# A change to a kernel

A Trainium2 kernel in raw Bass. Each change is traced through the code before it is run; then its result is given, and at the end why.

## The inputs

From the reference program:

~~~python
kernel_name = 'mk_decoder_postln_d1_seqx_r4_9c2466'
~~~

The reference program's inputs, by name, type and shape:

~~~text
x: float32 [4, 512, 512]
ctx_1024: float32 [4, 512, 256]
L0_attn_Wq: float32 [512, 512]
L0_attn_bq: float32 [512]
L0_attn_Wk: float32 [512, 512]
L0_attn_bk: float32 [512]
L0_attn_Wv: float32 [512, 512]
L0_attn_bv: float32 [512]
L0_attn_Wo: float32 [512, 512]
L0_attn_bo: float32 [512]
L0_xattn_Wq: float32 [128, 256]
L0_xattn_bq: float32 [128]
L0_xattn_Wk: float32 [128, 256]
L0_xattn_bk: float32 [128]
L0_ffn_w_gate: float32 [2048, 512]
L0_ffn_w_up: float32 [2048, 512]
L0_ffn_w_down: float32 [512, 2048]
~~~

## The kernel

This version passes the check below. Parts that the changes do not touch are left out, as marked.

~~~python
from contextlib import ExitStack
import numpy as np
import concourse.bass as bass
from concourse import mybir
F32 = mybir.dt.float32
F32R = mybir.dt.float32r
ALU = mybir.AluOpType
ACT = mybir.ActivationFunctionType
AX = mybir.AxisListType
P = 128
B, S, E = 4, 512, 512
H, D = 16, 32
CTX, DK = 256, 128
HID = 2048
ST = S // P
KT = E // P
CT = CTX // P
G = H // 4
TILES = 16
PROBS = 4
SLOTS = G * TILES
HT = HID // P
EPS = 1e-5
MASKED = -1e30
LAG = 3
ROW = (3, 2, 0, 1)
SWAP = [i ^ 1 for i in range(32)]
FIRST = TILES + 3
PLAN = {("r", 0): 21, ("v", 2): 22, ("t", 2): 27, ("q", 3): 27, ("k", 3): 31, ("v", 3): 35, ("r", 1): 39,
        ("t", 3): 41, ("q", 4): 47, ("k", 4): 51, ("r", 2): 55, ("v", 4): 56, ("t", 4): 61, ("q", 5): 61,
        ("k", 5): 65, ("r", 3): 69, ("v", 5): 70, ("t", 5): 75, ("q", 6): 75, ("k", 6): 79}
SPLIT_X = (39, 40, 41, 42)
OUTPUT = {73: 0, 75: 1, 77: 2, 79: 3}
def plan(turn):
    if turn == "first":
        return {(kind, g - G): t - SLOTS for (kind, g), t in PLAN.items() if t >= SLOTS and kind != "r"}
    return {(kind, g): t for (kind, g), t in PLAN.items() if turn == "loop" or g < G}
def halves(turn, later):
    keys = [(("q", 1), PLAN["q", G + 1] - SLOTS)] + list(plan("first").items()) + list(plan("loop").items())
    keys = [((kind, g), t + later) for (kind, g), t in keys if kind in "qk" and (turn != "last" or g < G)]
    return [(key, t) for key, t in keys if t in span(turn)]
def span(turn):
    return range(FIRST) if turn == "first" else range(FIRST, FIRST + SLOTS)
class Count:
    def __init__(self, sem, per, base=0):
        self.sem, self.per, self.base = sem, per, base
    def at(self, b, k):
        return b * self.per + (self.base + k)
def passed(eng, b, count):
    if not isinstance(b, int):
        eng.sem_inc(count.sem, 1)
def attention_phase(nc, ctx, d, x1_dram):
    def sb(name, shape, dt=F32):
        return ctx.enter_context(nc.sbuf_tensor(name, shape, dt))
    def sem(name, per=0, base=0):
        return Count(ctx.enter_context(nc.semaphore(name)), per, base)
    w_hi = sb("w_hi", [P, 3 * G, KT, P], F32R)
    w_lo = sb("w_lo", [P, 3 * G, KT, P], F32R)
    wo_hi = sb("wo_hi", [P, KT, E], F32R)
    wo_lo = sb("wo_lo", [P, KT, E], F32R)
    x_raw = sb("x_raw", [P, KT, S])
    xT_hi = sb("xT_hi", [P, KT, S], F32R)
    xT_lo = sb("xT_lo", [P, KT, S], F32R)
    res = sb("res", [P, ST, E])
    qs = sb("qs", [P, 2, 4, S], F32R)
    ks = sb("ks", [P, 2, 4, S], F32R)
    raw = sb("raw", [P, 2, S])
    swp = sb("swp", [P, S])
    rot = sb("rot", [P, S])
    qk_hi = sb("qk_hi", [P, 2, S], F32R)
    qk_lo = sb("qk_lo", [P, 2, S], F32R)
    vT = sb("vT", [P, S])
    vg = sb("vg", [P, 2, ST, P])
    prob = sb("prob", [P, PROBS, S])
    pT = sb("pT", [P, 4, 10 * P])
    nmax = sb("nmax", [P, 2, TILES])
    rsum = sb("rsum", [P, 2, ST, 4])
    rrec = sb("rrec", [P, TILES])
    rb = sb("rb", [P, ST, 4, D])
    o = sb("heads", [P, S])
    oT_hi = sb("oT_hi", [P, G, S], F32R)
    oT_lo = sb("oT_lo", [P, G, S], F32R)
    cos = sb("cos", [P, S])
    sin = sb("sin", [P, S])
    mask = sb("mask", [P, S])
    ident = sb("ident", [P, P])
    bcol = sb("bcol", [P, 3 * G])
    bo = sb("bo", [P, E])
    stats = sb("stats", [P, ST, 6])
    mv = sb("mv", [P, ST, 2])
    rstd = sb("rstd", [P, ST])
    veps = sb("veps", [P, ST])
    mhalf = sb("mhalf", [P, 1])
    def w_stage(c):
        if c < G - 1:
            return pT[:].rearrange("p h n -> p (h n)")[:, 3 * KT * P * c:3 * KT * P * (c + 1)]
        return res[:].rearrange("p s e -> p (s e)")[:, 0:3 * KT * P if c < G else KT * E]
    pj = ctx.enter_context(nc.psum_tensor("pj", [P, 2, S], F32))
    ps = ctx.enter_context(nc.psum_tensor("ps", [P, 2, S], F32))
    pa = ctx.enter_context(nc.psum_tensor("pa", [P, S], F32))
    pb = ctx.enter_context(nc.psum_tensor("pb", [P, S], F32))
    pc = ctx.enter_context(nc.psum_tensor("pc", [P, S], F32))
    pv = ctx.enter_context(nc.psum_tensor("pv", [P, S], F32))
    scratch = nc.dram_tensor("qk_scratch", (4 * P, S), F32, kind="Internal").ap()
    WEIGHTED = [(0, 0, 1, 6), (0, 1, 1, 8), (1, 1, 1, 9), (0, 2, 2, 0), (1, 2, 2, 2), (2, 2, 2, 4), (3, 3, 1, 7)]
    const_in = sem("const_in")
    sp_passed, dve_passed, pool_passed = (sem(f"{n}_passed") for n in ("sp", "dve", "pool"))
    w_in = [sem(f"w_in{c}") for c in range(G + 1)]
    w_hi_done, w_lo_done = sem("w_hi_done"), sem("w_lo_done")
    x_in = sem("x_in", 16, 16)
    xhi_done = sem("xhi_done", KT, KT)
    xlo_done = sem("xlo_done", KT, KT)
    pj_full = sem("pj_full", len(PLAN), 10)
    pj_moved = sem("pj_moved", len(PLAN), 10)
    swap_done = sem("swap_done", 2 * G, 2)
    sin_done = sem("sin_done", 2 * G, 2)
    cos_done = sem("cos_done", 2 * G, 2)
    rot_done = sem("rot_done", 2 * G, 2)
    qkhi_done = sem("qkhi_done", 2 * G, 2)
    qklo_done = sem("qklo_done", 2 * G, 2)
    stored = sem("stored", 64 * G, 64)
    stacked = sem("stacked", 128 * G, 128)
    s_done = sem("s_done", SLOTS)
    max_done = sem("max_done", SLOTS)
    exp_done = sem("exp_done", SLOTS)
    t_done = sem("t_done", SLOTS)
    a_moved, b_moved, c_moved = (sem(f"{n}_moved", H) for n in "abc")
    rec_done = sem("rec_done", G)
    rb_done = sem("rb_done", G)
    av_done = sem("av_done", G)
    o_done = sem("o_done", G)
    ohi_done, olo_done = sem("ohi_done", G), sem("olo_done", G)
    wo_done = sem("wo_done", ST)
    res_in = sem("res_in", 16)
    res_done = sem("res_done", ST)
    z_done = sem("z_done", ST)
    stats_done = sem("stats_done", ST)
    mv_done = sem("mv_done", ST)
    rstd_done = sem("rstd_done", ST)
    veps_done = sem("veps_done", ST)
    x1_done = sem("x1_done", ST)
    x1_stored = sem("x1_stored", 16, 16)
    half_done = sem("half_done")
    before = [("q", 0), ("k", 0), ("v", 0), ("t", 0), ("q", 1)] + list(plan("first"))
    USES = {turn: {key: n for n, key in enumerate(plan(turn))} | {key: n - len(before) for n, key in enumerate(before)}
            for turn in ("loop", "last")}
    USES["first"] = USES["loop"]
    def wait_moved(eng, b, turn, kind, g):
        eng.wait_ge(pj_moved.sem, pj_moved.at(b, USES[turn][kind, g] + 1))
    block = ctx.enter_context(nc.Block())
    @block.sync
    def _(sp):
        sp.dma_start(x_raw[:], d["xT"][0:P, :]).then_inc(x_in.sem, 16)
        sp.dma_start(w_stage(0), d["w_qkv"][0:P, :]).then_inc(w_in[0].sem, 16)
        for dst, name in ((bcol, "bcol"), (cos, "cos"), (sin, "sin"), (ident, "ident"), (mask, "mask")):
# ... lines 156 to 162 left out
        def stack(b, g):
            for u in range(2):
                m = 2 * (g - 1) + u
                rows = 2 * u * P
                if g and not u:
                    sp.wait_ge(stacked.sem, stacked.at(b, 128 * (g - 1)))
                    passed(sp, b, sp_passed)
# ... lines 170 to 183 left out
        def turn(b, kind):
            stack(b, 2)
            if kind == "loop":
                sp.wait_ge(xhi_done.sem, xhi_done.at(b, 0))
                passed(sp, b, sp_passed)
                sp.wait_ge(xlo_done.sem, xlo_done.at(b, 0))
                passed(sp, b, sp_passed)
                sp.dma_start(x_raw[:], d["xT"][bass.ts(b + 1, P), :]).then_inc(x_in.sem, 16)
            sp.wait_ge(x1_stored.sem, x1_stored.at(b, 0))
            passed(sp, b, sp_passed)
            sp.dma_start(res[:], d["x"][bass.ts(b, P), :]).then_inc(res_in.sem, 16)
            for g in range(3, G + 2 if kind == "loop" else G):
                stack(b, g)
            sp.wait_ge(x1_done.sem, x1_done.at(b, ST))
# ... lines 198 to 204 left out
        with sp.Fori(0, B - 1) as b:
            turn(b, "loop")
        turn(B - 1, "last")
        sp.wait_ge(x1_stored.sem, x1_stored.at(B - 1, 16))
    @block.tensor
    def _(pe):
        def open_pj(b, turn, key):
            n = USES[turn][key]
            if n >= 2 - len(before):
                pe.wait_ge(pj_moved.sem, pj_moved.at(b, n - 1))
            return n % 2
        def close(mm, count):
            mm.then_inc(count.sem, 1)
        def projection(b, turn, kind, g, k):
            if k == 0:
                open_pj(b, turn, (kind, g))
                if kind == "q" and g in (0, G):
                    pe.wait_ge(xhi_done.sem, xhi_done.at(b, 0 if g < G else KT))
                    pe.wait_ge(xlo_done.sem, xlo_done.at(b, 0 if g < G else KT))
            bank = USES[turn][kind, g] % 2
            tile = 3 * (g % G) + "qkv".index(kind)
            for part, (w, x) in enumerate(((w_hi, xT_hi), (w_lo, xT_hi), (w_hi, xT_lo))):
                mm = pe.matmul(pj[:, bank, :], w[:, tile, k, :], x[:, k, :],
                               start=(part == 0 and k == 0), stop=(part == 2 and k == KT - 1))
            if k == KT - 1:
                close(mm, pj_full)
        def values(b, turn, g):
            bank = open_pj(b, turn, ("t", g))
            wait_moved(pe, b, turn, "v", g)
            for s in range(ST):
                mm = pe.transpose(pj[:, bank, s * P:(s + 1) * P], vT[:, s * P:(s + 1) * P], ident[:])
            close(mm, pj_full)
        def recips(b, turn, g):
            bank = open_pj(b, turn, ("r", g))
            pe.wait_ge(rb_done.sem, rb_done.at(b, g + 1))
            for s in range(ST):
                mm = pe.transpose(pj[:, bank, s * P:(s + 1) * P], rb[:, s, :, :].rearrange("p r d -> p (r d)"), ident[:])
            close(mm, pj_full)
        def scores(b, t):
            g, r, s = t // TILES, t % TILES // ST, ROW[t % ST]
            if t % TILES == 0:
                pe.wait_ge(stacked.sem, stacked.at(b, 128 * g))
            if t >= 2:
                pe.wait_ge(max_done.sem, max_done.at(b, t - 1))
            w = max(2, s + 1) * P
            close(pe.matmul(ps[:, t % 2, 0:w], qs[:, g % 2, r, s * P:(s + 1) * P], ks[:, g % 2, r, 0:w],
                            start=True, stop=True), s_done)
        def transposes(b, t):
            h, s = t // ST, ROW[t % ST]
            pe.wait_ge(exp_done.sem, exp_done.at(b, t + 1))
            if h and s:
                moved = (c_moved, b_moved, a_moved)[s - 1]
                pe.wait_ge(moved.sem, moved.at(b, h))
            for k in range(s + 1):
                dst = (pb, pc, pb, pa)[s]
                c = (k if s else 3) * P
                mm = pe.transpose(dst[:, c:c + P], prob[:, t % PROBS, k * P:(k + 1) * P], ident[:])
            close(mm, t_done)
        def weighted(b, turn, g):
            for moved in (a_moved, b_moved, c_moved):
                pe.wait_ge(moved.sem, moved.at(b, 4 * g + 4))
            wait_moved(pe, b, turn, "t", g)
            if g:
                pe.wait_ge(o_done.sem, o_done.at(b, g))
            for k, s, n, at in WEIGHTED:
                for r in range(4):
                    mm = pe.matmul(pv[D * r:D * r + D, s * P:(s + n) * P], vg[:, g % 2, k, D * r:D * r + D],
                                   pT[:, r, at * P:(at + n) * P], start=(k == 0), stop=(k == s + n - 1),
                                   tile_position=(0, D * r))
            close(mm, av_done)
        def output(b, s, part):
# ... lines 276 to 283 left out
            for k in range(KT // 2 * part, KT // 2 * (part + 1)):
                for p, (w, x) in enumerate(((wo_hi, oT_hi), (wo_lo, oT_hi), (wo_hi, oT_lo))):
                    mm = pe.matmul(pv[:], x[:, k, s * P:(s + 1) * P], w[:, k, :],
                                   start=(p == 0 and k == 0), stop=(p == 2 and k == KT - 1))
            if part:
                close(mm, wo_done)
        def slots(b, turn):
            end = SLOTS if turn == "last" else FIRST + SLOTS
            for t in span(turn):
                if t < end:
                    scores(b, t)
                for (kind, g), first in plan(turn).items():
                    if kind in "qkv" and first <= t < first + 4:
                        projection(b, turn, kind, g, t - first)
                    elif kind == "t" and t == first:
                        values(b, turn, g)
                    elif kind == "r" and t == first:
                        recips(b, turn, g)
                if LAG <= t < end + LAG:
                    transposes(b, t - LAG)
                if turn != "first" and t % TILES == 3 and t // TILES <= G:
                    weighted(b, turn, t // TILES - 1)
                if turn != "first":
                    for part in range(2):
                        if t - part in OUTPUT:
                            output(b, OUTPUT[t - part], part)
        def load_wait(c):
            pe.wait_ge(w_hi_done.sem, c)
            pe.wait_ge(w_lo_done.sem, c)
        load_wait(1)
        for kind in "qkv":
            for k in range(KT):
                projection(0, "first", kind, 0, k)
        pe.wait_ge(const_in.sem, 16 * 6)
        values(0, "first", 0)
        load_wait(2)
        for k in range(KT):
            projection(0, "first", "q", 1, k)
        load_wait(G)
        slots(0, "first")
        with pe.Fori(0, B - 1) as b:
            slots(b, "loop")
        slots(B - 1, "last")
    @block.scalar
    def _(act):
        def w_half(c):
            act.wait_ge(w_in[c].sem, 16)
            dst = w_hi[:, 3 * c:3 * c + 3, :, :] if c < G else wo_hi[:]
            flat = "p a k m -> p (a k m)" if c < G else "p k m -> p (k m)"
            act.copy(dst.rearrange(flat), w_stage(c)).then_inc(w_hi_done.sem, 1)
        def x_half(b, k, first=False):
            if not first and k == 0:
                n = USES["loop"]["v", G - 1]
                act.wait_ge(pj_full.sem, pj_full.at(b, n + 1))
                act.wait_ge(x_in.sem, x_in.at(b, 16))
            act.copy(xT_hi[:, k, :], x_raw[:, k, :]).then_inc(xhi_done.sem, 1)
        def from_pj(b, turn, kind, g):
            n = USES[turn][kind, g]
            act.wait_ge(pj_full.sem, pj_full.at(b, n + 1))
            src = pj[:, n % 2, :]
            if kind in "qk":
                u = "qk".index(kind)
                m = 2 * (g - 1) + u
                if g:
                    act.wait_ge(swap_done.sem, swap_done.at(b, m - 1))
                    act.wait_ge(cos_done.sem, cos_done.at(b, m - 1))
                ins = act.activation(raw[:, u, :], src, ACT.Identity, bias=bcol[:, 3 * (g % G) + u:3 * (g % G) + u + 1])
            elif kind == "v":
                ins = act.activation(vT[:], src, ACT.Identity, bias=bcol[:, 3 * (g % G) + 2:3 * (g % G) + 3])
            elif kind == "t":
                if g >= 2:
                    act.wait_ge(av_done.sem, av_done.at(b, g - 1))
                ins = act.copy(vg[:, g % 2, :, :].rearrange("p s m -> p (s m)"), src)
            else:
                if g:
                    act.wait_ge(olo_done.sem, olo_done.at(b, g))
                ins = act.copy(o[:], src)
            ins.then_inc(pj_moved.sem, 1)
        def qk_half(b, u, g):
            m = 2 * (g - 1) + u
            act.wait_ge(rot_done.sem, rot_done.at(b, m + 1))
            if g:
                act.wait_ge(stored.sem, stored.at(b, 64 * (g - 1)))
            act.copy(qk_hi[:, u, :], rot[:]).then_inc(qkhi_done.sem, 1)
        def exp(b, t):
            g, i, s = t // TILES, t % TILES, ROW[t % ST]
            w = (s + 1) * P
            act.wait_ge(max_done.sem, max_done.at(b, t + 1))
            act.activation(prob[:, t % PROBS, 0:w], prob[:, t % PROBS, 0:w], ACT.Exp, bias=nmax[:, g % 2, i:i + 1], scale=-1.0,
                           accum_out=rsum[:, g % 2, s, i // ST:i // ST + 1]).then_inc(exp_done.sem, 1)
        def move_a(b, h):
            if h >= 4:
                act.wait_ge(av_done.sem, av_done.at(b, h // 4))
            act.wait_ge(t_done.sem, t_done.at(b, ST * h + 1))
            act.copy(pT[:, h % 4, 0:8 * P].rearrange("p (k u m) -> p u k m", u=2, m=P)[:, 1, :, :],
                     pa[:].rearrange("p (k m) -> p k m", m=P)).then_inc(a_moved.sem, 1)
        def o_half(b, g):
            act.wait_ge(o_done.sem, o_done.at(b, g + 1))
            act.copy(oT_hi[:, g, :], o[:]).then_inc(ohi_done.sem, 1)
        def slots(b, turn):
            end = SLOTS if turn == "last" else FIRST + SLOTS
            for t in span(turn):
                if t < end:
                    exp(b, t)
                if t % ST == 0 and ST <= t < end + ST:
                    move_a(b, t // ST - 1)
                for (kind, g), first in plan(turn).items():
                    if t == first + (3 if kind in "qkv" else 0):
                        from_pj(b, turn, kind, g)
                for (kind, g), first in halves(turn, 6):
                    if t == first:
                        qk_half(b, "qk".index(kind), g)
                for g in range(G):
                    if turn != "first" and t == PLAN["r", g] + 2:
                        o_half(b, g)
                if turn == "loop" and t in SPLIT_X:
                    x_half(b, SPLIT_X.index(t))
        act.wait_ge(x_in.sem, 16)
        for k in range(KT):
            x_half(0, k, True)
        w_half(0)
        act.wait_ge(const_in.sem, 16 * 6)
        for u in range(2):
            from_pj(0, "first", "qk"[u], 0)
        w_half(1)
        qk_half(0, 0, 0)
        from_pj(0, "first", "v", 0)
        qk_half(0, 1, 0)
        from_pj(0, "first", "t", 0)
        from_pj(0, "first", "q", 1)
        for c in range(2, G + 1):
            w_half(c)
        slots(0, "first")
        with act.Fori(0, B - 1) as b:
            slots(b, "loop")
        slots(B - 1, "last")
    @block.vector
    def _(dve):
        def w_half(c):
            dve.wait_ge(w_hi_done.sem, c + 1)
            hi, lo = (w_hi[:, 3 * c:3 * c + 3, :, :], w_lo[:, 3 * c:3 * c + 3, :, :]) if c < G else (wo_hi[:], wo_lo[:])
            flat = "p a k m -> p (a k m)" if c < G else "p k m -> p (k m)"
            dve.tensor_tensor(lo.rearrange(flat), w_stage(c), hi.rearrange(flat).bitcast(F32),
                              ALU.subtract).then_inc(w_lo_done.sem, 1)
        def rotate(b, turn, u, g):
            m = 2 * (g - 1) + u
            wait_moved(dve, b, turn, "qk"[u], g)
            if g or u:
                dve.wait_ge(rot_done.sem, rot_done.at(b, m))
            passed(dve, b, dve_passed)
            dve.stream_shuffle(swp[:], raw[:, u, :], SWAP).then_inc(swap_done.sem, 1)
            dve.wait_ge(swap_done.sem, swap_done.at(b, m + 1))
            dve.tensor_tensor(swp[:], swp[:], sin[:], ALU.mult).then_inc(sin_done.sem, 1)
        def row_max(b, t):
            g, i, s = t // TILES, t % TILES, ROW[t % ST]
            w = (s + 1) * P
            dve.wait_ge(s_done.sem, s_done.at(b, t + 1))
            if t >= PROBS:
                dve.wait_ge(t_done.sem, t_done.at(b, t + 1 - PROBS))
            passed(dve, b, dve_passed)
            dve.tensor_tensor_reduce(prob[:, t % PROBS, 0:w], ps[:, t % 2, 0:w], mask[:, S - w:S], -D ** -0.5, 3e38,
                                     ALU.add, ALU.min, accum_out=nmax[:, g % 2, i:i + 1]).then_inc(max_done.sem, 1)
        def move_b(b, h):
            if h >= 4:
                dve.wait_ge(av_done.sem, av_done.at(b, h // 4))
            dve.wait_ge(t_done.sem, t_done.at(b, ST * h + 3))
            dve.tensor_copy(pT[:, h % 4, 0:8 * P].rearrange("p (k u m) -> p u k m", u=2, m=P)[:, 0, :, :],
                            pb[:].rearrange("p (k m) -> p k m", m=P)).then_inc(b_moved.sem, 1)
        def move_c(b, h):
            dve.wait_ge(t_done.sem, t_done.at(b, ST * h + 4))
            dve.tensor_copy(pT[:, h % 4, 8 * P:10 * P], pc[:, 0:2 * P]).then_inc(c_moved.sem, 1)
        def recips(b, g):
            dve.wait_ge(exp_done.sem, exp_done.at(b, TILES * (g + 1)))
            dve.reciprocal(rrec[:], rsum[:, g % 2, :, :].rearrange("p s r -> p (s r)")).then_inc(rec_done.sem, 1)
            dve.wait_ge(rec_done.sem, rec_done.at(b, g + 1))
            dve.tensor_copy(rb[:], rrec[:].rearrange("p (s r) -> p s r", r=4).unsqueeze(3)
                            .to_broadcast([P, ST, 4, D])).then_inc(rb_done.sem, 1)
        def normalize(b, turn, g):
            dve.wait_ge(av_done.sem, av_done.at(b, g + 1))
            wait_moved(dve, b, turn, "r", g)
            dve.tensor_tensor(o[:], pv[:], o[:], ALU.mult).then_inc(o_done.sem, 1)
        def summed(b, s):
            if s == 0:
                dve.wait_ge(res_done.sem, res_done.at(b, ST))
            dve.wait_ge(wo_done.sem, wo_done.at(b, s + 1))
            dve.tensor_tensor(res[:, s, :], pv[:], res[:, s, :], ALU.add).then_inc(z_done.sem, 1)
        def moments(b, s):
            dve.wait_ge(z_done.sem, z_done.at(b, s + 1))
            dve.bn_stats(stats[:, s, :], res[:, s, :]).then_inc(stats_done.sem, 1)
            dve.wait_ge(stats_done.sem, stats_done.at(b, s + 1))
            passed(dve, b, dve_passed)
            dve.bn_aggr(mv[:, s, :], stats[:, s, :]).then_inc(mv_done.sem, 1)
        def layer_norm(b, s):
            dve.wait_ge(rstd_done.sem, rstd_done.at(b, s + 1))
            dve.tensor_scalar(res[:, s, :], res[:, s, :], mv[:, s, 0:1], rstd[:, s:s + 1],
                              ALU.subtract, ALU.mult).then_inc(x1_done.sem, 1)
        def slots(b, turn):
            end = SLOTS if turn == "last" else FIRST + SLOTS
            for t in span(turn):
                if t < end:
                    row_max(b, t)
                if t % ST == 1 and ST <= t < end + ST:
                    move_b(b, t // ST - 1)
                if t % ST == 2 and ST <= t < end + ST:
                    move_c(b, t // ST - 1)
                if turn != "first" and t % TILES == 3 and t // TILES <= G:
                    recips(b, t // TILES - 1)
                for (kind, g), first in halves(turn, 4):
                    if t == first:
                        rotate(b, turn, "qk".index(kind), g)
                if turn == "first":
                    continue
                for g in range(G):
                    if t == PLAN["r", g] + 1:
                        normalize(b, turn, g)
                if t - 1 in OUTPUT:
                    summed(b, OUTPUT[t - 1])
                if t - 2 in OUTPUT:
                    moments(b, OUTPUT[t - 2])
                if t - 4 in OUTPUT:
                    layer_norm(b, OUTPUT[t - 4])
            if turn != "first":
                layer_norm(b, ST - 1)
        w_half(0)
        dve.wait_ge(const_in.sem, 16 * 6)
        rotate(0, "first", 0, 0)
        rotate(0, "first", 1, 0)
        for c in range(1, G + 1):
            w_half(c)
        slots(0, "first")
        with dve.Fori(0, B - 1) as b:
            slots(b, "loop")
        slots(B - 1, "last")
    @block.gpsimd
    def _(pool):
        def x_half(b, k, first=False):
            pool.wait_ge(xhi_done.sem, k + 1 if first else xhi_done.at(b, k + 1))
            pool.tensor_tensor(xT_lo[:, k, :], x_raw[:, k, :], xT_hi[:, k, :].bitcast(F32),
                               ALU.subtract).then_inc(xlo_done.sem, 1)
        def rotate(b, turn, u, g):
            m = 2 * (g - 1) + u
            wait_moved(pool, b, turn, "qk"[u], g)
            if g or u:
                pool.wait_ge(qklo_done.sem, qklo_done.at(b, m))
            pool.tensor_tensor(rot[:], raw[:, u, :], cos[:], ALU.mult).then_inc(cos_done.sem, 1)
            pool.wait_ge(cos_done.sem, cos_done.at(b, m + 1))
            pool.wait_ge(sin_done.sem, sin_done.at(b, m + 1))
            pool.tensor_tensor(rot[:], rot[:], swp[:], ALU.add).then_inc(rot_done.sem, 1)
            pool.wait_ge(qkhi_done.sem, qkhi_done.at(b, m + 1))
            pool.tensor_tensor(qk_lo[:, u, :], rot[:], qk_hi[:, u, :].bitcast(F32),
                               ALU.subtract).then_inc(qklo_done.sem, 1)
        def o_half(b, g):
            pool.wait_ge(ohi_done.sem, ohi_done.at(b, g + 1))
            pool.tensor_tensor(oT_lo[:, g, :], o[:], oT_hi[:, g, :].bitcast(F32),
                               ALU.subtract).then_inc(olo_done.sem, 1)
        def residual(b):
            pool.wait_ge(res_in.sem, res_in.at(b, 16))
            for s in range(ST):
                pool.tensor_tensor(res[:, s, :], res[:, s, :], bo[:], ALU.add).then_inc(res_done.sem, 1)
        def root(b, s):
            pool.wait_ge(mv_done.sem, mv_done.at(b, s + 1))
            passed(pool, b, pool_passed)
            pool.tensor_scalar(veps[:, s:s + 1], mv[:, s, 1:2], EPS, None, ALU.add).then_inc(veps_done.sem, 1)
            pool.wait_ge(veps_done.sem, veps_done.at(b, s + 1))
            pool.tensor_tensor(rstd[:, s:s + 1], veps[:, s:s + 1], mhalf[:], ALU.pow).then_inc(rstd_done.sem, 1)
        def slots(b, turn):
            for t in span(turn):
                for (kind, g), first in halves(turn, 4):
                    if t == first:
                        rotate(b, turn, "qk".index(kind), g)
                if turn == "first":
                    continue
                for g in range(G):
                    if t == PLAN["r", g] + 2:
                        o_half(b, g)
                if turn == "loop" and t in SPLIT_X:
                    x_half(b, SPLIT_X.index(t))
                if t == PLAN["q", G]:
                    residual(b)
                if t - 2 in OUTPUT:
                    root(b, OUTPUT[t - 2])
        pool.memset(mhalf[:], -0.5).then_inc(half_done.sem, 1)
        for k in range(KT):
            x_half(0, k, True)
        pool.wait_ge(const_in.sem, 16 * 6)
        rotate(0, "first", 0, 0)
        rotate(0, "first", 1, 0)
        pool.wait_ge(half_done.sem, 1)
        slots(0, "first")
        with pool.Fori(0, B - 1) as b:
            slots(b, "loop")
        slots(B - 1, "last")
NR = 4
BESIDE = {0: [("ctx", 0)], 1: [("qk", 0)], 2: [("e", 0), ("e", 1)], 3: [("e", 2), ("e", 3)],
          4: [("a", 0), ("a", 1)], 5: [("a", 2), ("a", 3)], 6: [("t", 0), ("t", 1)], 7: [("t", 2), ("t", 3)],
          8: [("m", 0)], 9: [("m", 1)], 10: [("m", 2)], 11: [("m", 3)]}
def feed_forward_phase(nc, ctx, d, x1_dram, out):
    def sb(name, shape, dt=F32):
        return ctx.enter_context(nc.sbuf_tensor(name, shape, dt))
    def sem(name, per=0, base=0):
        return Count(ctx.enter_context(nc.semaphore(name)), per, base)
    f_raw = sb("f_raw", [P, NR, 2 * KT * P + E])
    gu_hi = sb("gu_hi", [P, 2, 2, KT, P], F32R)
    gu_lo = sb("gu_lo", [P, 2, 2, KT, P], F32R)
    dn_hi = sb("dn_hi", [P, 2, E], F32R)
    dn_lo = sb("dn_lo", [P, 2, E], F32R)
    c_raw = sb("c_raw", [P, CT, S])
    c_hi = sb("c_hi", [P, CT, S], F32R)
    c_lo = sb("c_lo", [P, CT, S], F32R)
    p_raw = sb("p_raw", [P, 2, CT, DK])
    p_hi = sb("p_hi", [P, 2, CT, DK], F32R)
    p_lo = sb("p_lo", [P, 2, CT, DK], F32R)
    pbias = sb("pbias", [P, 2])
    qk = sb("cqk", [P, 2, S])
    qk_hi = sb("cqk_hi", [P, 2, S], F32R)
    qk_lo = sb("cqk_lo", [P, 2, S], F32R)
    e = sb("e", [P, KT, S])
    att_hi = sb("att_hi", [P, KT, S], F32R)
    att_lo = sb("att_lo", [P, KT, S], F32R)
    emax = sb("emax", [P, KT])
    nemax = sb("nemax", [P, KT])
    esum = sb("esum", [P, KT])
    erec = sb("erec", [P, KT])
    x = sb("x12", [P, ST, E])
    x1T_hi = sb("x1T_hi", [P, KT, S], F32R)
    x1T_lo = sb("x1T_lo", [P, KT, S], F32R)
    x2T_hi = sb("x2T_hi", [P, KT, S], F32R)
    x2T_lo = sb("x2T_lo", [P, KT, S], F32R)
    fin = sb("fin", [P, ST, E])
    th = sb("th", [P, S])
    half = sb("half", [P, S])
    gated = sb("gated", [P, S])
    g_hi = sb("g_hi", [P, 2, S], F32R)
    g_lo = sb("g_lo", [P, 2, S], F32R)
    ident = sb("ident2", [P, P])
    mhalf = sb("mhalf2", [P, 1])
    one = sb("one", [P, 1])
    stats, mv, veps, rstd = ([sb(f"{n}{k}", [P, ST, w]) for k in (2, 3)]
                             for n, w in (("stats", 6), ("mv", 2), ("veps", 1), ("rstd", 1)))
    pg = ctx.enter_context(nc.psum_tensor("pg", [P, S], F32))
    pu = ctx.enter_context(nc.psum_tensor("pu", [P, S], F32))
    pd = ctx.enter_context(nc.psum_tensor("pd", [P, ST, E], F32))
    px = ctx.enter_context(nc.psum_tensor("px", [P, 2, S], F32))
    const_in = sem("const2_in")
    sp_passed, dve_passed, pool_passed = (sem(f"{n}_passed2") for n in ("sp", "dve", "pool"))
    p_hi_done, p_lo_done = sem("p_hi_done"), sem("p_lo_done")
    half_done = sem("half2_done")
    x1_in = sem("x1_in", 16, 16)
    c_in = sem("c_in", 16, 16)
    chi_done, clo_done = sem("chi_done", 1, 1), sem("clo_done", 1, 1)
    qk_full, qk_moved = sem("cqk_full", 2, 2), sem("cqk_moved", 2, 2)
    qkhi_done, qklo_done = sem("cqkhi_done", 2, 2), sem("cqklo_done", 2, 2)
    e_full = sem("e_full", KT, KT)
    emax_done, nemax_done = sem("emax_done", KT, KT), sem("nemax_done", KT, KT)
    e_done = sem("e_done", KT, KT)
    erec_done, att_done = sem("erec_done", KT, KT), sem("att_done", KT, KT)
    a_full = sem("a_full", KT, KT)
    ahi_done, alo_done = sem("ahi_done", KT, KT), sem("alo_done", KT, KT)
    t1_full, t1hi_done, t1lo_done = (sem(n, ST, ST) for n in ("t1_full", "t1hi_done", "t1lo_done"))
    t2_full, t2hi_done, t2lo_done = (sem(n, ST, ST) for n in ("t2_full", "t2hi_done", "t2lo_done"))
    m_full = sem("m_full", ST, ST)
    raw_in = [sem(f"raw_in{n}", 16 * HT // NR) for n in range(NR)]
    guhi_done, gulo_done = sem("guhi_done", HT), sem("gulo_done", HT)
    dnhi_done, dnlo_done = sem("dnhi_done", HT), sem("dnlo_done", HT)
    g_full, u_full, d_full = sem("g_full", HT), sem("u_full", HT), sem("d_full", HT)
    th_done, half_done3, gated_done = sem("th_done", HT), sem("gate_read", HT), sem("gated_done", HT)
    ghi_done, glo_done = sem("ghi_done", HT), sem("glo_done", HT)
    fin_in = sem("fin_in", 16)
    out_done = sem("out_done", 16)
    z_done = [sem("z2_done", ST, ST), sem("z3_done", ST, 1)]
    stats_done, mv_done, veps_done, rstd_done, ln_done = (
        [sem(f"{n}{k}_done", ST, (ST, 0)[k - 2]) for k in (2, 3)] for n in ("stats", "mv", "veps", "rstd", "ln"))
    block = ctx.enter_context(nc.Block())
    @block.sync
    def _(sp):
        def context(b):
            sp.dma_start(c_raw[:], d["cT"][bass.ts(b + 1, P), :]).then_inc(c_in.sem, 16)
        def features(b):
            sp.dma_start(x[:], x1_dram[bass.ts(b + 1, P), :]).then_inc(x1_in.sem, 16)
        def weights(c):
            sp.dma_start(f_raw[:, c % NR, :], d["w_ffn"][c * P:(c + 1) * P, :]).then_inc(raw_in[c % NR].sem, 16)
        def batch(b, last):
            if not last:
                sp.wait_ge(chi_done.sem, chi_done.at(b, 0))
                passed(sp, b, sp_passed)
                sp.wait_ge(clo_done.sem, clo_done.at(b, 0))
                passed(sp, b, sp_passed)
                context(b)
            sp.wait_ge(ln_done[0].sem, ln_done[0].at(b, 0))
            sp.dma_start(fin[:], x[:]).then_inc(fin_in.sem, 16)
            sp.wait_ge(fin_in.sem, fin_in.at(b, 16))
            passed(sp, b, sp_passed)
            if not last:
                sp.wait_ge(t2lo_done.sem, t2lo_done.at(b, 0))
                passed(sp, b, sp_passed)
                features(b)
            for j in range(HT - NR if last else HT):
# ... lines 681 to 699 left out
    def _(pe):
        def close(mm, count):
            mm.then_inc(count.sem, 1)
        def three(dst, n, stationary, moving, first=True, final=True):
            for part, (a, c) in enumerate(((0, 0), (1, 0), (0, 1))):
                for k in range(n):
                    mm = pe.matmul(dst, stationary(k)[a], moving(k)[c], start=(first and part == 0 and k == 0),
                                   stop=(final and part == 2 and k == n - 1))
            return mm
        def transposed(b, full, s, bank, src=x):
            for k in range(KT):
                mm = pe.transpose(px[:, bank, k * P:(k + 1) * P], src[:, s, k * P:(k + 1) * P], ident[:])
            close(mm, full)
        def beside(b, kind, n):
            if kind == "qk":
                pe.wait_ge(clo_done.sem, clo_done.at(b, 1))
                pe.wait_ge(chi_done.sem, chi_done.at(b, 1))
# ... lines 717 to 776 left out
        def down(b, j):
            if j == 0:
                pe.wait_ge(z_done[1].sem, z_done[1].at(b, 0))
            pe.wait_ge(dnhi_done.sem, dnhi_done.at(b, j + 1))
            pe.wait_ge(dnlo_done.sem, dnlo_done.at(b, j + 1))
            pe.wait_ge(ghi_done.sem, ghi_done.at(b, j + 1))
            pe.wait_ge(glo_done.sem, glo_done.at(b, j + 1))
            for s in range(ST):
                cols = slice(s * P, (s + 1) * P)
                mm = three(pd[:, s, :], 1, lambda k: (g_hi[:, j % 2, cols], g_lo[:, j % 2, cols]),
                           lambda k: (dn_hi[:, j % 2, :], dn_lo[:, j % 2, :]), j == 0, j == HT - 1)
            close(mm, d_full)
        def batch(b, last):
            for j in range(HT):
                hidden(b, j, 0)
                hidden(b, j, 1)
                if not last:
                    for kind, n in BESIDE.get(j, []):
                        beside(b, kind, n)
                    if j == HT - 1:
                        beside(b, "u", 0)
                if j:
                    down(b, j - 1)
            down(b, HT - 1)
# ... lines 801 to 811 left out
    def _(act):
        def gu_half(b, j):
            act.wait_ge(raw_in[j % NR].sem, raw_in[j % NR].at(b, 16 * (j // NR + 1)))
            if j >= 2:
                act.wait_ge(u_full.sem, u_full.at(b, j - 1))
            act.copy(gu_hi[:, j % 2, :, :, :].rearrange("p u k m -> p (u k m)"),
                     f_raw[:, j % NR, 0:2 * KT * P]).then_inc(guhi_done.sem, 1)
        def dn_half(b, j):
            if j >= 2:
                act.wait_ge(d_full.sem, d_full.at(b, j - 1))
            act.copy(dn_hi[:, j % 2, :], f_raw[:, j % NR, 2 * KT * P:]).then_inc(dnhi_done.sem, 1)
        def t_half(b, full, done, dst, s):
            act.wait_ge(full.sem, full.at(b, s + 1))
            act.copy(dst[:, :, s * P:(s + 1) * P], px[:, s % 2, :].rearrange("p (k m) -> p k m", m=P)).then_inc(done.sem, 1)
        def beside(b, steps):
            for kind, n in steps:
                if kind == "ctx":
                    act.wait_ge(c_in.sem, c_in.at(b, 16))
                    act.copy(c_hi[:].rearrange("p k s -> p (k s)"), c_raw[:].rearrange("p k s -> p (k s)")).then_inc(chi_done.sem, 1)
                elif kind == "qk":
                    for u in range(2):
                        act.wait_ge(qk_full.sem, qk_full.at(b, u + 1))
                        act.activation(qk[:, u, :], px[:, u, :], ACT.Identity, bias=pbias[:, u:u + 1]).then_inc(qk_moved.sem, 1)
                    for u in range(2):
                        act.wait_ge(qk_moved.sem, qk_moved.at(b, u + 1))
                        act.copy(qk_hi[:, u, :], qk[:, u, :]).then_inc(qkhi_done.sem, 1)
                elif kind == "e":
                    act.wait_ge(nemax_done.sem, nemax_done.at(b, n + 1))
# ... lines 840 to 845 left out
        def transposed(b):
            for s in range(ST):
                t_half(b, t2_full, t2hi_done, x2T_hi, s)
        def batch(b, last):
            for j in range(HT):
# ... lines 851 to 855 left out
                if more:
                    gu_half(b, j + 1)
                if j == HT - 1 and not last:
                    transposed(b)
                act.wait_ge(gated_done.sem, gated_done.at(b, j + 1))
# ... lines 861 to 879 left out
    def _(dve):
        def gu_half(b, j):
            dve.wait_ge(guhi_done.sem, guhi_done.at(b, j + 1))
            if j >= 2:
                dve.wait_ge(u_full.sem, u_full.at(b, j - 1))
            flat = "p u k m -> p (u k m)"
            dve.tensor_tensor(gu_lo[:, j % 2, :, :, :].rearrange(flat), f_raw[:, j % NR, 0:2 * KT * P],
                              gu_hi[:, j % 2, :, :, :].rearrange(flat).bitcast(F32), ALU.subtract).then_inc(gulo_done.sem, 1)
        def dn_half(b, j):
            dve.wait_ge(dnhi_done.sem, dnhi_done.at(b, j + 1))
            if j >= 2:
                dve.wait_ge(d_full.sem, d_full.at(b, j - 1))
            dve.tensor_tensor(dn_lo[:, j % 2, :], f_raw[:, j % NR, 2 * KT * P:], dn_hi[:, j % 2, :].bitcast(F32),
                              ALU.subtract).then_inc(dnlo_done.sem, 1)
        def t_half(b, hi_done, done, hi, lo, s):
            cols = slice(s * P, (s + 1) * P)
            dve.wait_ge(hi_done.sem, hi_done.at(b, s + 1))
            dve.tensor_tensor(lo[:, :, cols], px[:, s % 2, :].rearrange("p (k m) -> p k m", m=P),
                              hi[:, :, cols].bitcast(F32), ALU.subtract).then_inc(done.sem, 1)
        def summed(b, which, full, src, dst, s, n):
            z, st, m = z_done[which], stats_done[which], mv_done[which]
            dve.wait_ge(full.sem, full.at(b, n))
            dve.tensor_tensor(dst[:, s, :], src, dst[:, s, :], ALU.add).then_inc(z.sem, 1)
            dve.wait_ge(z.sem, z.at(b, s + 1))
            dve.bn_stats(stats[which][:, s, :], dst[:, s, :]).then_inc(st.sem, 1)
            dve.wait_ge(st.sem, st.at(b, s + 1))
            passed(dve, b, dve_passed)
            dve.bn_aggr(mv[which][:, s, :], stats[which][:, s, :]).then_inc(m.sem, 1)
        def normalized(b, which, dst, s):
            dve.wait_ge(rstd_done[which].sem, rstd_done[which].at(b, s + 1))
            dve.tensor_scalar(dst[:, s, :], dst[:, s, :], mv[which][:, s, 0:1], rstd[which][:, s, :],
                              ALU.subtract, ALU.mult).then_inc(ln_done[which].sem, 1)
        def beside(b, steps):
            for kind, n in steps:
# ... lines 914 to 930 left out
        def after(b, steps):
            for kind, n in steps:
                if kind == "m":
                    normalized(b, 0, x, n)
        def transposed(b):
            for s in range(ST):
                t_half(b, t2hi_done, t2lo_done, x2T_hi, x2T_lo, s)
        def batch(b, last):
            for j in range(HT):
# ... lines 940 to 950 left out
                dve.scalar_tensor_tensor(gated[:], half[:], 0.5, pu[:], ALU.mult, ALU.mult).then_inc(gated_done.sem, 1)
                if j == HT - 1 and not last:
                    transposed(b)
                if not last:
# ... lines 955 to 967 left out
        dve.tensor_tensor(p_lo[:].rearrange(flat), p_raw[:].rearrange(flat), p_hi[:].rearrange(flat).bitcast(F32),
                          ALU.subtract).then_inc(p_lo_done.sem, 1)
        gu_half(0, 0)
        dn_half(0, 0)
# ... lines 972 to 979 left out
    def _(pool):
        def root(b, which, s):
            pool.wait_ge(mv_done[which].sem, mv_done[which].at(b, s + 1))
            passed(pool, b, pool_passed)
            pool.tensor_scalar(veps[which][:, s, :], mv[which][:, s, 1:2], EPS, None, ALU.add).then_inc(veps_done[which].sem, 1)
            pool.wait_ge(veps_done[which].sem, veps_done[which].at(b, s + 1))
            pool.tensor_tensor(rstd[which][:, s, :], veps[which][:, s, :], mhalf[:], ALU.pow).then_inc(rstd_done[which].sem, 1)
        def beside(b, steps):
            for kind, n in steps:
                if kind == "ctx":
                    pool.wait_ge(chi_done.sem, chi_done.at(b, 1))
                    pool.tensor_tensor(c_lo[:].rearrange("p k s -> p (k s)"), c_raw[:].rearrange("p k s -> p (k s)"),
                                       c_hi[:].rearrange("p k s -> p (k s)").bitcast(F32), ALU.subtract).then_inc(clo_done.sem, 1)
                elif kind == "qk":
                    for u in range(2):
                        pool.wait_ge(qkhi_done.sem, qkhi_done.at(b, u + 1))
                        pool.tensor_tensor(qk_lo[:, u, :], qk[:, u, :], qk_hi[:, u, :].bitcast(F32),
                                           ALU.subtract).then_inc(qklo_done.sem, 1)
                elif kind == "m":
                    root(b, 0, n)
        def batch(b, last):
            for j in range(HT):
                pool.wait_ge(ghi_done.sem, ghi_done.at(b, j + 1))
                if j >= 2:
                    pool.wait_ge(d_full.sem, d_full.at(b, j - 1))
                pool.tensor_tensor(g_lo[:, j % 2, :], gated[:], g_hi[:, j % 2, :].bitcast(F32),
                                   ALU.subtract).then_inc(glo_done.sem, 1)
                if not last:
                    beside(b, BESIDE.get(j, []))
            for s in range(ST):
                root(b, 1, s)
        pool.memset(mhalf[:], -0.5).then_inc(half_done.sem, 1)
        pool.wait_ge(half_done.sem, 1)
# ... lines 1013 to 1017 left out
def layouts(a):
    def tiles(w):
        return w.reshape(-1, P, w.shape[1]).transpose(1, 0, 2)
    pos = np.arange(S, dtype=np.float32)
    theta = np.power(np.float32(10000.0), -np.arange(0, D, 2, dtype=np.float32) / D)
    angle = pos[None, :] * np.tile(np.repeat(theta, 2), 4)[:, None]
    sign = np.tile(np.array([-1.0, 1.0], np.float32), P // 2)[:, None]
# ... lines 1025 to 1028 left out
    return {
# ... lines 1030 to 1037 left out
        "cT": a["ctx_1024"].reshape(B, S, CT, P).transpose(0, 3, 2, 1).reshape(B * P, CT * S),
        "w_ctx": np.stack([tiles(a[f"L0_xattn_W{n}"].T) for n in "qk"]).transpose(1, 0, 2, 3).reshape(P, 2 * CT * DK),
        "bctx": np.stack([a["L0_xattn_bq"], a["L0_xattn_bk"]]).T,
        "w_ffn": np.concatenate(
# ... lines 1042 to 1045 left out
def decoder_layer(nc, d, out):
    x1_dram = nc.dram_tensor("x1_scratch", (B * P, ST * E), F32, kind="Internal").ap()
    with ExitStack() as ctx:
        attention_phase(nc, ctx, d, x1_dram)
    with ExitStack() as ctx:
        feed_forward_phase(nc, ctx, d, x1_dram, out)
def kernel(**inputs):
# ... lines 1053 to 1056 left out
    for name, a in layouts({k: np.asarray(v) for k, v in inputs.items()}).items():
        a = np.ascontiguousarray(a)
        arrays[f"in_{name}"] = a
        d[name] = nc.dram_tensor(f"in_{name}", a.shape, F32, kind="ExternalInput").ap()
    out = nc.dram_tensor("out", (B * P, ST * E), F32, kind="ExternalOutput").ap()
# ... lines 1062 to 1065 left out
~~~

## The check

Each version is built for the chip and then run in the instruction-level simulator with its race detector on. The run must end, and the outputs must be finite and agree with the reference within bounds. A version can fail by a data race, a semaphore race, a deadlock, NaN or inf, wrong values, a read of memory that it has not written, or a refusal by the build. The simulator fills memory that was never written with NaN and refuses most reads of bytes that still belong to an earlier tile. The race detector takes semaphore waits and drains, with what follows from them, as order. Queue order serves between TensorE's matmuls and transposes, except in the row-tile case below; on another engine it does not order a compute instruction's write after an earlier compute instruction's read, whatever the distance. It also counts as data races, when nothing orders them, two engines on one PSUM bank and 32-partition quadrant, reads included; two matmuls from different row tiles of one tiling mode into one bank and quadrant; and two Pool instructions in which different Q7 cores both read or both write the same 16 partitions, the cores being counted from each operand's start partition. A wait on an engine's compute instruction covers its earlier compute instructions. Most reads of SBUF or PSUM bytes last written under another tensor's name are refused, padding included.

## Change 1, to the kernel above

~~~diff
--- before.py
+++ after.py
@@ -27,10 +27,10 @@
 SWAP = [i ^ 1 for i in range(32)]
 FIRST = TILES + 3
 PLAN = {("r", 0): 21, ("v", 2): 22, ("t", 2): 27, ("q", 3): 27, ("k", 3): 31, ("v", 3): 35, ("r", 1): 39,
-        ("t", 3): 41, ("q", 4): 47, ("k", 4): 51, ("r", 2): 55, ("v", 4): 56, ("t", 4): 61, ("q", 5): 61,
-        ("k", 5): 65, ("r", 3): 69, ("v", 5): 70, ("t", 5): 75, ("q", 6): 75, ("k", 6): 79}
+        ("t", 3): 41, ("q", 4): 44, ("k", 4): 48, ("v", 4): 52, ("r", 2): 56, ("t", 4): 58, ("q", 5): 60,
+        ("k", 5): 64, ("r", 3): 68, ("v", 5): 69, ("t", 5): 74, ("q", 6): 75, ("k", 6): 79}
 SPLIT_X = (39, 40, 41, 42)
-OUTPUT = {73: 0, 75: 1, 77: 2, 79: 3}
+OUTPUT = {71: 0, 73: 1, 75: 2, 77: 3}
 def plan(turn):
     if turn == "first":
         return {(kind, g - G): t - SLOTS for (kind, g), t in PLAN.items() if t >= SLOTS and kind != "r"}
@@ -394,7 +394,7 @@
                     if t == first:
                         qk_half(b, "qk".index(kind), g)
                 for g in range(G):
-                    if turn != "first" and t == PLAN["r", g] + 2:
+                    if turn != "first" and t == PLAN["r", g] + 1:
                         o_half(b, g)
                 if turn == "loop" and t in SPLIT_X:
                     x_half(b, SPLIT_X.index(t))
@@ -462,6 +462,10 @@
             dve.wait_ge(av_done.sem, av_done.at(b, g + 1))
             wait_moved(dve, b, turn, "r", g)
             dve.tensor_tensor(o[:], pv[:], o[:], ALU.mult).then_inc(o_done.sem, 1)
+        def x_half(b, k):
+            dve.wait_ge(xhi_done.sem, xhi_done.at(b, k + 1))
+            dve.tensor_tensor(xT_lo[:, k, :], x_raw[:, k, :], xT_hi[:, k, :].bitcast(F32),
+                              ALU.subtract).then_inc(xlo_done.sem, 1)
         def summed(b, s):
             if s == 0:
                 dve.wait_ge(res_done.sem, res_done.at(b, ST))
@@ -493,6 +497,8 @@
                         rotate(b, turn, "qk".index(kind), g)
                 if turn == "first":
                     continue
+                if turn == "loop" and t - 1 in SPLIT_X[1::2]:
+                    x_half(b, SPLIT_X.index(t - 1))
                 for g in range(G):
                     if t == PLAN["r", g] + 1:
                         normalize(b, turn, g)
@@ -529,6 +535,8 @@
             pool.wait_ge(cos_done.sem, cos_done.at(b, m + 1))
             pool.wait_ge(sin_done.sem, sin_done.at(b, m + 1))
             pool.tensor_tensor(rot[:], rot[:], swp[:], ALU.add).then_inc(rot_done.sem, 1)
+        def qk_half(b, u, g):
+            m = 2 * (g - 1) + u
             pool.wait_ge(qkhi_done.sem, qkhi_done.at(b, m + 1))
             pool.tensor_tensor(qk_lo[:, u, :], rot[:], qk_hi[:, u, :].bitcast(F32),
                                ALU.subtract).then_inc(qklo_done.sem, 1)
@@ -548,26 +556,30 @@
             pool.tensor_tensor(rstd[:, s:s + 1], veps[:, s:s + 1], mhalf[:], ALU.pow).then_inc(rstd_done.sem, 1)
         def slots(b, turn):
             for t in span(turn):
+                if turn != "first" and t - 2 in OUTPUT:
+                    root(b, OUTPUT[t - 2])
                 for (kind, g), first in halves(turn, 4):
                     if t == first:
                         rotate(b, turn, "qk".index(kind), g)
+                for (kind, g), first in halves(turn, 6):
+                    if t == first:
+                        qk_half(b, "qk".index(kind), g)
                 if turn == "first":
                     continue
+                if turn == "loop" and t in SPLIT_X[::2]:
+                    x_half(b, SPLIT_X.index(t))
                 for g in range(G):
-                    if t == PLAN["r", g] + 2:
+                    if t == PLAN["r", g] + 1:
                         o_half(b, g)
-                if turn == "loop" and t in SPLIT_X:
-                    x_half(b, SPLIT_X.index(t))
                 if t == PLAN["q", G]:
                     residual(b)
-                if t - 2 in OUTPUT:
-                    root(b, OUTPUT[t - 2])
         pool.memset(mhalf[:], -0.5).then_inc(half_done.sem, 1)
         for k in range(KT):
             x_half(0, k, True)
         pool.wait_ge(const_in.sem, 16 * 6)
-        rotate(0, "first", 0, 0)
-        rotate(0, "first", 1, 0)
+        for u in range(2):
+            rotate(0, "first", u, 0)
+            qk_half(0, u, 0)
         pool.wait_ge(half_done.sem, 1)
         slots(0, "first")
         with pool.Fori(0, B - 1) as b:
~~~

### Trace

1. The diff, hunk by hunk.
 - PLAN retimes q4/k4/v4/r2/t4/q5/k5/r3/v5/t5 and puts v4 before r2. OUTPUT becomes slots 71, 73, 75, 77 (was 73 to 79). Touches `pj` banks, `pv`, `res`, and the counts from USES.
 - Scalar `o_half` moves from r+2 to r+1 (`o`, `oT_hi`, `ohi_done`).
 - Vector gets `x_half` (`xT_lo`, `x_raw`, `xT_hi`, `xlo_done`).
 - Vector `slots` calls it for k=1 and k=3, one slot late.
 - Pool `rotate` splits; `qk_half` writes `qk_lo`.
 - Pool `slots`: `root` moves first, `qk_half` at +6, `x_half` only for k=0 and k=2, `o_half` at r+1. The prologue calls `rotate` and `qk_half` in pairs.

2. PLAN numbering. Do the USES indices still match the order in which TensorE fills `pj`? Loop indices: r0 0, v2 1, t2 2, q3 3, k3 4, v3 5, r1 6, t3 7, q4 8, k4 9, v4 10, r2 11, t4 12, q5 13, k5 14, r3 15, v5 16, t5 17, q6 18, k6 19. Closing slots from q4 on: 47, 51, 55, 56, 58, 63, 67, 68, 72, 74, 78, 82. They rise with the index, so banks n % 2 alternate in issue order. `plan("first")` keeps entries at t >= 64 other than r: k1 0, v1 5, t1 10, q2 11, k2 15. That is five, so `before` has 10 entries, the base of `pj_full`.

3. Rotation times. `("q", 1)` stands at 60 - 64 = -4: rotate at 0, half at 2. k1: 4 and 6. q2: 15 and 17. k2: 19 and 21, hence in the loop span 19 to 82. q3: 31, 33; k3: 35, 37; q4: 48, 50; k4: 52, 54; q5: 64, 66; k5: 68, 70; q6: 79, 81; k6 would be 83, which is the next trip's 19. Can Pool meet a `rotate` before the previous `qk_half`? `pool.wait_ge(qklo_done.sem, qklo_done.at(b, m))` would then hang. Each half precedes the next rotate (33 before 35, 66 before 68, 81 before 83), so the queue advances. In the prologue the pairing repeats the old order.

4. `rot` between the two halves. The next Pool write of `rot` follows the `qklo_done` wait, and that subtraction followed `qkhi_done.at(b, m + 1)`, incremented by ScalarE's read of `rot`. The reads are covered.

5. `xlo_done` now has two incrementing engines: Pool k=0 (39), Vector k=1 (41), Pool k=2 (41), Vector k=3 (43). Could a wait be met by a different set? The waits are `at(b, 0)` = 4b+4 and `at(b, KT)` = 4b+8, which are full totals. The next trip's increments need `x_in`, whose DMA follows sync's wait for the total. Only the complete set meets each value.
 The operands are SBUF, all from partition 0, legal on VectorE. Overwriting `xT_lo` follows `xhi_done`, which follows ScalarE's wait for v3's `pj_full`. TensorE's q4 at slot 44 waits for both totals, and Vector's slot 43 has no wait on TensorE beyond scores 43. No cycle appears.

6. r3 at 68: `weighted(3)` and Vector's reciprocals at 67, TensorE `recips` at 68, ScalarE copies at 68, Vector `normalize` at 69, `o_half` at 69 on ScalarE and Pool behind `o_done` and `ohi_done`. The order of waits is intact. The waits at the head of `output` are left out and are not judged.

7. `pv` at the trip's end. Output(3) runs at 77 and 78, `summed(3)` on Vector at 78. The next `weighted(0)` waits for `b_moved` of h=3, moved at slot 81, later on the same queue than `summed(3)`. A wait on an engine's compute instruction covers its earlier compute instructions, so this closes.

8. The remaining OUTPUT users on Vector, with real slots. `if t - 1 in OUTPUT`: summed at 72, 74, 76, 78. `if t - 2 in OUTPUT`: moments at 73, 75, 77, 79; Pool's `root` at the same slots. `if t - 4 in OUTPUT: layer_norm(b, OUTPUT[t - 4])`: 75, 77, 79, 81 for s = 0, 1, 2, 3.
 The span is `range(FIRST, FIRST + SLOTS)`, 19 to 82. With the old table s=3 fell at 79+4 = 83, outside the span, and that is why the tail stands after the loop: `if turn != "first": layer_norm(b, ST - 1)`. No hunk touches that tail. With the new table 77+4 = 81 lies inside. Does s=3 therefore run twice? Yes: once at 81 and once after slot 82, in every loop trip and in the last turn.

9. Consequences, b=0. `layer_norm` reads and writes `res[:, 3, :]` and increments `x1_done`. The count after slot 81 is 4; the duplicate makes it 5, while `x1_done = sem("x1_done", ST)` allots 4 per batch.
 Is the duplicate ordered after the first? Its only wait is `rstd_done.at(b, 4)`, incremented by Pool before the first call, so it is already met. Between the two calls Vector runs only slot 82. There `row_max(82)` waits for scores 82, which TensorE issues after `max_done.at(b, 81)`, that is `row_max(80)`, issued before slot 81's `layer_norm`. Its wait for `t_done` and `move_c`'s wait for `t_done` 80 rest on exps up to 79. None needs the first call to be complete.
 So the second call reads and writes `res[:, 3, :]` with nothing behind the first call's read and write. The Trainium skill's VectorE page says that the DRAIN does not make a same-engine read-after-write safe, and the check does not order a write after an earlier read on this queue.

10. A second face of the same fault. Sync waits with `sp.wait_ge(x1_done.sem, x1_done.at(b, ST))`, value 4 at b=0. Four increments exist after slot 81, so sync may go on while the duplicate is still to rewrite the fourth block. What follows that wait is left out, so the exact transfer is not claimed. At b=1 the value 8 is met after only three of that trip's increments (5 + 3).
 The values would also be wrong if the duplicate landed: block 3 becomes ((z - m)·r - m)·r.

11. Weighing. The retimed PLAN, the split halves and the shared `xlo_done` close. The duplicated `layer_norm(b, 3)` is certain, from the first loop trip on. Its unordered accesses to `res[:, 3, :]` are reported in the first trip, before a comparison of outputs could show the doubly normalized block. All `x1_done` increments come from one queue, so a semaphore race ranks below. The forecast is a data race on `res`, with wrong values next.

Verdict before the run: it fails with a data race (chance of passing: 3 in 100).

### Result

The version failed with a data race.

~~~text
RaceCondition: Single-core race (core 0)
READ(res) without proper synchronization with prior op WRITE(res) which is DVE instruction #264, but this READ is only synchronized with DVE instructions through #260.
Prior Instruction I-3714 : DVE TensorScalarPtr wait:S[rstd_done]>=R[DVE_tmp_3547] out=[dt.float32@res_set+1536:[[2048, 128], [1, 512]]] in=[dt.float32@res_set+1536:[[2048, 128], [1, 512]], dt.float32@mv_set+6:[[8, 128], [1, 1]], dt.float32@rstd_set+3:[[4, 128], [1, 1]]] op0=AluOpType.subtract reverse0=False op1=AluOpType.mult reverse1=False apply_transpose=False is_tensor_scalar_addr=False is_scalar_tensor_tensor=False is_tensor_tensor_scan=False negate_second_output=False  update:S[x1_done]++1
Current Instruction I-3724 : DVE TensorScalarPtr wait:S[rstd_done]>=R[DVE_tmp_3547] out=[dt.float32@res_set+1536:[[2048, 128], [1, 512]]] in=[dt.float32@res_set+1536:[[2048, 128], [1, 512]], dt.float32@mv_set+6:[[8, 128], [1, 1]], dt.float32@rstd_set+3:[[4, 128], [1, 1]]] op0=AluOpType.subtract reverse0=False op1=AluOpType.mult reverse1=False apply_transpose=False is_tensor_scalar_addr=False is_scalar_tensor_tensor=False is_tensor_tensor_scan=False negate_second_output=False  update:S[x1_done]++1
~~~

## Trying a fix

Steps 8 and 9 found this fault: DVE instruction #264 (I-3714) is `layer_norm(b, 3)` at slot 81, and I-3724 is the unchanged tail after slot 82. Both address `res_set+1536`; the second is synchronized only through #260. The tail must go.

~~~diff
--- before.py
+++ after.py
@@ -509,6 +509,4 @@
                 if t - 4 in OUTPUT:
                     layer_norm(b, OUTPUT[t - 4])
-            if turn != "first":
-                layer_norm(b, ST - 1)
         w_half(0)
         dve.wait_ge(const_in.sem, 16 * 6)
~~~

The layer norms now run once each at slots 75, 77, 79 and 81, also in the last turn, so `x1_done` gains exactly 4 per batch and sync's totals fit again. No wait or buffer is added. Pool's `root` for block 3 at slot 79 precedes slot 81. The remaining risk is a fault hidden so far in the retimed PLAN or in the left-out waits of `output`; the printed waits show none. Chance of passing: 90 in 100.

The patched version passed the check.

The run confirms that the tail was the fault and shows no second one behind it; the patched version was not run on a chip. The patch cures the fault: block 3 is normalized once, at slot 81, and `x1_done` counts 4 per batch. It gives up no overlap and no part of the change. Guarding the call inside the loop would also have served. The retimed PLAN and the other hunks passed together; none was tested alone.

## Why change 1 failed

The deciding rule is the check's: on VectorE, queue order alone does not order a read after an earlier write. The Trainium skill's VectorE page measured that one intervening VectorE instruction removes the stale read, and slot 82 stands between these two calls. Before the change the in-loop slot for s=3 was 83, outside the span, so the tail was its only call.

A chip would be harmed (not run): block 3 would be subtracted and scaled twice, and the surplus increment lets sync's `x1_done` wait pass after only three of the next trip's increments.

The trace in hindsight. The forecast was right. Step 8 decided it by setting the recounted slots against the untouched tail, and step 9 by showing that slot 82 adds no wait that covers the first call. Both hold.

Step 11's "in the first trip" is not stated by the message, which numbers no trip. Steps 6 and 10 named left-out lines without relying on them. The second fault, the fifth `x1_done` increment, is gone in the patched version. Its pass settles, for the simulator, the doubts about PLAN, the split halves and `xlo_done`.

To carry over. When a slot table is moved earlier, recompute every offset use against the end of the span, and check whether a tail call written for an entry that used to fall outside now repeats work done inside.
